# A change to a kernel

A Trainium2 kernel in raw Bass. Each change is traced through the code before it is run; then its result is given, and at the end why.

## The inputs

From the reference program:

~~~python
kernel_name = 'mk_conv_preact_d2_conv_nchw32_r2_99e93e'
_drawn_inputs = setup_inputs
def setup_inputs(seed: int=0):
    np.random.seed(seed)
    _w = jnp.asarray
    def _rec_inputs():
        import jax
        import jax.numpy as jnp
        _gk = jax.random.key(seed)
        x = -0.000125 + 0.9999 * jax.random.normal(jax.random.fold_in(_gk, 1), (16, 32, 128, 128), jnp.float32)
        return x
    x = _rec_inputs()
    def _L0_conv_setup():
        import jax, jax.numpy as jnp
        import numpy as np
        STRIDE = 1
        PADDING = 1
        key = jax.random.key(seed)
        k1, k2 = jax.random.split(key)
        x = jax.random.normal(k1, (16, 32, 128, 128), dtype=jnp.float32)
        weight = jax.random.normal(k2, (32, 32, 3, 3), dtype=jnp.float32) * 0.05
        threshold = jnp.array([0.04], dtype=jnp.float32)
        return {'x': x, 'weight': weight, 'threshold': threshold}
    _L0_conv_all = _L0_conv_setup()
    _L0_conv_in = {k: v for k, v in _L0_conv_all.items() if k in ('weight', 'threshold')}
    del _L0_conv_all
    def _L1_conv_setup():
        import jax, jax.numpy as jnp
        import numpy as np
        BS, CIN, COUT, H, W, K = (16, 32, 32, 112, 112, 5)
        key = jax.random.key(seed)
        k1, k2 = jax.random.split(key)
        img = jax.random.normal(k1, (BS, CIN, H, W), dtype=jnp.float32)
        kernel = jax.random.uniform(k2, (COUT, CIN, K, K), dtype=jnp.float32, minval=-0.1, maxval=0.1)
        bias = jnp.zeros((COUT,), dtype=jnp.float32)
        return {'img': img, 'kernel': kernel, 'bias': bias}
    _L1_conv_all = _L1_conv_setup()
    _L1_conv_in = {k: v for k, v in _L1_conv_all.items() if k in ('kernel', 'bias')}
    del _L1_conv_all
    return {'x': x, 'L0_conv_weight': _L0_conv_in['weight'], 'L0_conv_threshold': _L0_conv_in['threshold'], 'L1_conv_kernel': _L1_conv_in['kernel'], 'L1_conv_bias': _L1_conv_in['bias']}
def setup_inputs(seed=0):
    import zlib
    import numpy as np
    out = dict(_drawn_inputs(seed))
    spreads = {'L1_conv_bias': (0.0, 0.1)}
    factors = {}
    for name, (base, spread) in spreads.items():
        noise = np.random.default_rng([zlib.crc32(name.encode()), seed]).standard_normal(out[name].shape)
        drawn = base * np.exp(spread * noise) if base else spread * noise
        out[name] = jnp.asarray(drawn.astype(out[name].dtype))
    for name, factor in factors.items():
        out[name] = (out[name] * factor).astype(out[name].dtype)
    return out
~~~

## The kernel

This version passes the check below. Parts that the changes do not touch are left out, as marked.

~~~python
from contextlib import ExitStack
import concourse.bass as bass
import concourse.mybir as mybir
F32 = mybir.dt.float32
F16 = mybir.dt.float16
U32 = mybir.dt.uint32
ALU = mybir.AluOpType
ACT = mybir.ActivationFunctionType
AX = mybir.AxisListType
C = 32
Q = 4
P = Q * C
K3, K5 = 3, 5
GROUP = 2
EPS = 1e-5
BANKS = 4
LAG = 3
# ... lines 18 to 24 stand in the diff
    N, _, H, W = x.shape
    HALVES = 2 * N
    STEPS = HALVES + LAG
    PITCH = W + 4
    A = H // (2 * Q * Q)
    R3, R5 = A * Q + K3 - 1, A * Q + K5 - 1
    with ExitStack() as ctx:
        def sbuf(name, shape, dt=F32):
# ... lines 33 to 42 stand in the diff
        x3 = sbuf("x3", [P, R3, PITCH], F16)
        x5_hi = sbuf("x5_hi", [P, R5, PITCH], F16)
        x5_lo = sbuf("x5_lo", [P, R5, PITCH], F16)
        mix = sbuf("mix", [P, P])
        bn_in = sbuf("bn_in", [P, 2, 2, BANKS, 6])
        bn_out = sbuf("bn_out", [P, 2, BANKS, 6])
        mv = sbuf("mv", [P, 2, 2])
# ... lines 50 to 61 left out
        w3 = sbuf("w3", [P, T3, C])
        w5 = sbuf("w5", [P, T5, C])
        w3n = sbuf("w3n", [P, T3, C])
        s3_hi = sbuf("s3_hi", [P, T3, C], F16)
        s3_lo = sbuf("s3_lo", [P, T3, C], F16)
        s3 = sbuf("s3", [P, T3, C], F16)
        s5_hi = sbuf("s5_hi", [P, T5, C], F16)
        s5_lo = sbuf("s5_lo", [P, T5, C], F16)
        s5 = sbuf("s5", [P, T5, C], F16)
# ... lines 71 to 77 left out
        bound = sbuf("bound", [P, 2])
        power = sbuf("power", [P, 2])
        wfac = sbuf("wfac", [P, 2])
        unscale = sbuf("unscale", [P, 2])
        psum = ctx.enter_context(nc.psum_tensor("psum", [P, 8, A * W], F32))
        w3_loaded = sem("w3_loaded")
        w_loaded = sem("w_loaded")
        kept_counted = sem("kept_counted")
        w_bound = sem("w_bound")
        w5_bounded = sem("w5_bounded")
        wchain = sem("wchain")
        ones_set = sem("ones_set")
# ... lines 90 to 99 stand in the diff
        w3b_go = sem("w3b_go")
        bank3_go = sem("bank3_go")
        a5_go = sem("a5_go")
        b5_go = sem("b5_go")
        w5_go = sem("w5_go")
        mean_go = sem("mean_go")
        var_go = sem("var_go")
# ... lines 107 to 114 left out
        mv_ready = sem("mv_ready")
        mv_out = sem("mv_out")
        mv_in = sem("mv_in")
        mix_loaded = sem("mix_loaded")
        hi5_done = sem("hi5_done")
        conv5_out = sem("conv5_out")
        root_ready = sem("root_ready")
        norm1 = sem("norm1")
        norm2 = sem("norm2")
        scaled = sem("scaled")
        mid_made = sem("mid_made")
        bn_x = sem("bn_x")
        bn_mid = sem("bn_mid")
        var_ready = sem("var_ready")
        gstep = sem("gstep")
        out_added = sem("out_added")
        def has3(s):
            return 0 <= s < HALVES
# ... lines 133 to 144 stand in the diff
            return image.rearrange("c (i r j a) w -> r j c i (a w)", i=BANKS, r=2, j=Q)[r, j]
        def band(r, i, halo):
            first = A * Q * (2 * i + r) - halo
            return max(first, 0), min(first + A * Q + 2 * halo, H), max(-first, 0)
        def pad_rows(r, halo):
            return (0, slice(0, halo)) if r == 0 else (Q - 1, slice(A * Q + halo, A * Q + 2 * halo))
        block = ctx.enter_context(nc.Block())
        @block.sync
        def _(sp):
            def load_own(h):
# ... lines 155 to 217 stand in the diff
        @block.gpsimd
        def _(pool):
            for t in (x3, x5_hi, x5_lo):
# ... lines 221 to 233 stand in the diff
            nc.gpsimd.tensor_copy(s5_hi[:, :, :], w5[:, :, :]).then_inc(w5_split, 1)
            pool.wait_ge(w5_split, 2)
            nc.gpsimd.tensor_copy(s5[:, :, :], s5_hi[:, :, :]).then_inc(w5_go, 1)
            nc.gpsimd.tensor_tensor(s5_lo[:, :, :], w5[:, :, :], s5_hi[:, :, :], ALU.subtract).then_inc(w5_split, 1)
            def add_out(k, b):
                pool.wait_ge(conv5_out, BANKS * k + b + 1)
                m = mid[:, k % MID_SLOTS, b, :]
                nc.gpsimd.tensor_tensor(m, m, conv_out[:, b, :], ALU.add).then_inc(out_added, 1)
            for k in range(HALVES):
                for b in range(BANKS):
                    add_out(k, b)
        @block.scalar
        def _(act):
            def take_root(stat):
                act.wait_ge(var_ready, ROOTS.index(stat) + 1)
                at = column(stat[0])
                nc.scalar.activation(root[:, at], gvar[:, at], ACT.Sqrt).then_inc(root_ready, 1)
            def high3(h):
# ... lines 252 to 263 stand in the diff
                    act.wait_ge(out_added, BANKS * (k - 1) + b + 1)
                nc.scalar.activation(conv_out[:, b, :], psum[:, X5_BANK + b, :], ACT.Identity,
                                     bias=bias[:, 0:1], scale=unscale[:, 1:2]).then_inc(conv5_out, 1)
            def weights3(source, part, tokens):
                at, go = ((slice(0, 4), w3a_go), (slice(4, T3), w3b_go))[part]
                nc.scalar.activation(s3[:, at, :], source[:, at, :], ACT.Copy).then_inc(go, tokens)
# ... lines 270 to 281 stand in the diff
            for s in range(STEPS + 1):
                gathered = exchanged(s - 1)
                if has5(s - 1):
                    take_conv5(s - 1 - LAG, 0)
                if has3(s):
                    act.wait_ge(c3_early, 3 * s + 1)
                    weights3(s3_lo, 0, 1)
                if has5(s - 1):
                    take_conv5(s - 1 - LAG, 1)
                if has3(s):
                    act.wait_ge(c3_inner, 3 * s + 1)
                    weights3(s3_lo, 1, 1)
                if has5(s - 1):
                    take_conv5(s - 1 - LAG, 2)
                    take_conv5(s - 1 - LAG, 3)
                if has5(s):
                    act.drain().then_inc(a5_go, 1)
                if has3(s):
                    act.wait_ge(c3_whole, 2 * s + 1)
                    weights3(s3_hi, 0, 2)
                    weights3(s3_hi, 1, 2)
                if gathered:
                    gather_stats(s - 1)
                if has5(s):
                    if s == LAG:
# ... lines 307 to 329 stand in the diff
        def _(dve):
            nc.vector.memset(ones[:, :], 1.0).then_inc(ones_set, 1)
            steps_w = [0]
            steps_g = [0]
            def own_step(ins):
# ... lines 335 to 341 left out
            def largest(w, n):
                nc.vector.tensor_reduce(bound[:, n:n + 1], w[:, :, :].rearrange("p t o -> p (t o)"), AX.X,
                                        ALU.max, apply_absolute_value=True).then_inc(w_bound, 1)
            def power_of_two(n, sums):
                at = slice(n, n + 1)
                dve.wait_ge(w_summed, sums)
                own_step(nc.vector.tensor_scalar(power[:, at], psum[:, X5_BANK + n, 0:1], 2.0 ** -100, None, ALU.max))
                own_step(nc.vector.tensor_scalar(power[:, at].bitcast(U32), power[:, at].bitcast(U32), 0x7F800000, None,
                                                 ALU.bitwise_and))
                own_step(nc.vector.reciprocal(wfac[:, at], power[:, at]))
                own_step(nc.vector.tensor_scalar(wfac[:, at], wfac[:, at], WTOP, None, ALU.mult))
                own_step(nc.vector.tensor_scalar(unscale[:, at], power[:, at], 1.0 / (WTOP * PIX), None, ALU.mult))
            def split_w3():
                own_step(nc.vector.tensor_scalar(w3n[:, :, :], w3n[:, :, :], wfac[:, 0:1], None, ALU.mult))
# ... lines 356 to 358 left out
                nc.vector.tensor_tensor(s3_lo[:, 0:T3 - 1, :], w3n[:, 1:T3, :], s3_hi[:, 0:T3 - 1, :], ALU.subtract)
                nc.vector.tensor_tensor(s3_lo[:, T3 - 1:T3, :], w3n[:, 0:1, :], s3_hi[:, T3 - 1:T3, :], ALU.subtract)
                nc.vector.tensor_copy(s3[:, 4:T3, :], s3_hi[:, 4:T3, :]).then_inc(w3b_go, 1)
            def setup3():
                dve.wait_ge(w3_loaded, 16 * (Q + 1))
                own_step(nc.vector.tensor_reduce(score[:, :], w3[:, :, :], AX.X, ALU.add,
                                                 apply_absolute_value=True))
                own_step(nc.vector.tensor_scalar(small[:, 0:1], thr[:, :], 0.0, None, ALU.max))
                own_step(nc.vector.tensor_scalar(mask[:, :], score[:, :], 1.0 / C, small[:, 0:1], ALU.mult, ALU.subtract))
                own_step(nc.vector.tensor_scalar(mask[:, :], mask[:, :], 0.0, None, ALU.is_gt))
                own_step(nc.vector.tensor_scalar(mask0[:, :], score[:, :], 1.0 / C, 0.0, ALU.mult, ALU.is_gt))
                nc.vector.tensor_reduce(small[:, 1:2], mask[:, :], AX.X, ALU.add).then_inc(kept_counted, 1)
                dve.wait_ge(w_summed, 1)
                own_step(nc.vector.tensor_scalar(small[:, 2:3], psum[:, X5_BANK, 0:1], 1.0 / (Q * C * T3), 0.01,
                                                 ALU.mult, ALU.is_le))
                own_step(nc.vector.scalar_tensor_tensor(mask[:, :], mask0[:, :], small[:, 2:3], mask[:, :], ALU.mult, ALU.max))
                for t in range(T3):
                    ins = nc.vector.tensor_scalar(w3n[:, t, :], w3[:, t, :], mask[:, t:t + 1], None, ALU.mult)
                own_step(ins)
                largest(w3n, 0)
# ... lines 379 to 387 stand in the diff
                    src = bn_in[:, n % 2, :, :, :]
                else:
                    dve.wait_ge(bn_mid, BANKS * 2 * (n + 1))
                    src = bn_out[:, :, :, :]
                ins = nc.vector.bn_aggr(mv[:, 0 if kind == "x" else 1, :], src.rearrange("p r b k -> p (r b k)"))
                if told is not None:
                    ins.then_inc(told, 1)
            def mean_of(stat):
                at, number = column(stat[0]), ROOTS.index(stat)
                dve.wait_ge(mean_mixed, number + 1)
                stat_step(nc.vector.tensor_copy(gmean[:, at], psum[:, X5_BANK, 0:1]))
                stat_step(nc.vector.tensor_tensor(spread[:, :], mv[:, at.start, 0:1], gmean[:, at], ALU.subtract))
                stat_step(nc.vector.tensor_tensor(spread[:, :], spread[:, :], spread[:, :], ALU.mult))
                nc.vector.tensor_tensor(spread[:, :], spread[:, :], mv[:, at.start, 1:2], ALU.add).then_inc(var_go, 1)
            def variance_of(stat):
                dve.wait_ge(var_mixed, ROOTS.index(stat) + 1)
                nc.vector.tensor_scalar(gvar[:, column(stat[0])], psum[:, X5_BANK, 1:2], EPS, None, ALU.add).then_inc(var_ready, 1)
            def group_stats(stat):
                at = column(stat[0])
                means, variances = every_mv[:, :, at.start, 0], every_mv[:, :, at.start, 1]
                nc.vector.scalar_tensor_tensor(product[:, 0, :], variances, 1.0, mix[:, :], ALU.mult, ALU.mult,
                                               accum_out=sums[:, 0, at])
                stat_step(nc.vector.scalar_tensor_tensor(product[:, 1, :], means, 1.0, mix[:, :], ALU.mult, ALU.mult,
                                                         accum_out=gmean[:, at]))
                stat_step(nc.vector.scalar_tensor_tensor(deviation[:, :], means, gmean[:, at], mix[:, :],
                                                         ALU.subtract, ALU.mult))
                stat_step(nc.vector.scalar_tensor_tensor(product[:, 0, :], deviation[:, :], float(Q * GROUP), deviation[:, :],
                                                         ALU.mult, ALU.mult, accum_out=sums[:, 1, at]))
                nc.vector.scalar_tensor_tensor(gvar[:, at], sums[:, 0, at], EPS, sums[:, 1, at],
                                               ALU.add, ALU.add).then_inc(var_ready, 1)
            def scale_of(stat):
                at = column(stat[0])
                dve.wait_ge(root_ready, ROOTS.index(stat) + 1)
                stat_step(nc.vector.reciprocal(rinv[:, at], root[:, at]))
                stat_step(nc.vector.tensor_tensor(newton[:, at], gvar[:, at], rinv[:, at], ALU.mult))
                stat_step(nc.vector.tensor_tensor(newton[:, at], newton[:, at], rinv[:, at], ALU.mult))
                stat_step(nc.vector.tensor_scalar(newton[:, at], newton[:, at], -0.5, 1.5, ALU.mult, ALU.add))
# ... lines 425 to 466 stand in the diff
                scalings += 1
                clear_pad(0, h, scalings)
            def normalize5(k):
                nonlocal scalings
                normalize(1, k)
                scalings += 1
                clear_pad(1, k, scalings)
            setup3()
            scalings = 0
            stats_in(0, range(BANKS))
            stats_in(1, range(BANKS))
            aggregate("x", 0, mean_go)
# ... lines 479 to 521 stand in the diff
                if s > HALVES:
                    dve.drain().then_inc(bank3_go, 1)
# ... lines 524 to 556 stand in the diff
                nc.tensor.matmul(psum[:, bank, 0:1], ones[:, :], src, start=True, stop=True).then_inc(w_summed, 1)
            def tap(w, at, src, t, k, bank, start=False):
                dy, dx = divmod(t, k)
                x0 = 2 - k // 2 + dx
                for i in range(Q):
                    for j in range(Q):
                        ins = nc.tensor.matmul(
                            psum[quad(j), bank + i, :].rearrange("p (a w) -> p a w", a=A), w[quad(i), at, :],
                            src[quad(i), A * j + dy:A * (j + 1) + dy, x0:x0 + W],
                            start=start, stop=True, skip_group_check=True, tile_position=(i * C, j * C))
                return ins
            def first3():
                pe.wait_ge(x3_go, 1)
                pe.wait_ge(bank3_go, 1)
                tap(s3, T3 - 1, x3, 0, K3, X3_BANK, start=True)
            def inner3(visit):
                pe.wait_ge(x3_go, 1)
                pe.wait_ge(w3a_go, 1)
                for t in range(1, T3):
                    if t == 5:
                        pe.wait_ge(w3b_go, 1)
                    ins = tap(s3, t - 1, x3, t, K3, X3_BANK)
                    if t == 2:
                        pe.nop().then_inc(x3_go, -1)
                        pe.reg_add(visit, visit, 1)
# ... lines 582 to 588 left out
            def last3():
                tap(s3, T3 - 1, x3, 0, K3, X3_BANK).then_inc(c3_whole, 1)
            def first5():
                pe.wait_ge(a5_go, 1)
                pe.wait_ge(w5_go, 1)
                tap(s5, 0, x5_hi, 0, K5, X5_BANK, start=True)
            def inner5(visit5):
                pe.wait_ge(w5_go, 1)
                for t in range(1, T5):
                    ins = tap(s5, t, x5_hi, t, K5, X5_BANK)
# ... lines 599 to 603 left out
            def last5():
                tap(s5, 0, x5_hi, 0, K5, X5_BANK).then_inc(a5_whole, 1)
            def low_image(step, visit, visit5):
                pe.wait_ge(b5_go, 1)
                for t in range(T5):
                    ins = tap(s5_hi, t, x5_lo, t, K5, X5_BANK)
# ... lines 610 to 614 left out
                        pe.nop().then_inc(bank3_go, -1)
                    if t == 12:
                        pe.reg_mov(visit, 0)
                    if t == 14:
                        pe.reg_mov(visit5, 0)
# ... lines 620 to 631 stand in the diff
                for _ in range(n):
                    nc.tensor.matmul(psum[:, X5_BANK + 3, 0:P], ones[:, :], ones[:, :], start=True, stop=True)
            pe.wait_ge(ones_set, 1)
            pe.wait_ge(kept_counted, 1)
            over_partitions(X5_BANK, small[:, 1:2])
# ... lines 637 to 646 stand in the diff
            pe.reg_mov(step, 0)
            pe.reg_mov(visit, 0)
            pe.reg_mov(visit5, 0)
            pe.br("lead_first3")
            with nc.body("lead_first3", valid_engines=only):
                first3()
                pe.br("lead_inner3")
            with nc.body("lead_inner3", valid_engines=only):
                inner3(visit)
# ... lines 656 to 675 stand in the diff
                hint = pe.mark_branch_hint_location()
                first3()
                pe.br("inner3")
            with nc.body("inner3", valid_engines=only):
                inner3(visit)
                pe.br_lt(visit, 2, on_true="inner3", on_false="last3")
            with nc.body("last3", valid_engines=only):
                last3()
                pe.br_eq(visit, 3, on_true="inner5", on_false="first5")
            with nc.body("first5", valid_engines=only):
                first5()
                pe.br("inner5")
            with nc.body("inner5", valid_engines=only):
                inner5(visit5)
                pe.br_lt(visit5, 2, on_true="inner3", on_false="no3")
            with nc.body("no3", valid_engines=only):
                pe.br_eq(visit5, ALONE + 1, on_true="inner5", on_false="last5")
            with nc.body("last5", valid_engines=only):
                last5()
                pe.br("low_image")
            with nc.body("low_image", valid_engines=only):
                low_image(step, visit, visit5)
                pe.br_lt(step, HALVES, on_true="first3", on_false="past").branch_hint(hint)
            with nc.body("past", valid_engines=only):
                pe.reg_add(visit5, visit5, ALONE)
                pe.br_lt(step, STEPS, on_true="first5", on_false="all_done")
            nc.switch_bb("all_done")
_INS = ["x", "L0_conv_weight", "L0_conv_threshold", "L1_conv_kernel", "L1_conv_bias"]
def kernel(**inputs):
# ... lines 705 to 709 left out
    for name in _INS:
# ... lines 711 to 714 left out
        args.append(nc.dram_tensor(name + "_dram", a.shape, mybir.dt.from_np(a.dtype), kind="ExternalInput").ap())
    group = (np.arange(P) % C) // GROUP
    mix = (group[:, None] == group[None, :]).astype(np.float32) / (Q * GROUP)
    arrays["mix_dram"] = mix
    args.append(nc.dram_tensor("mix_dram", mix.shape, F32, kind="ExternalInput").ap())
# ... lines 720 to 723 left out
~~~

## The check

Each version is built for the chip and then run in the instruction-level simulator with its race detector on. The run must end, and the outputs must be finite and agree with the reference within bounds. A version can fail by a data race, a semaphore race, a deadlock, NaN or inf, wrong values, a read of memory that it has not written, or a refusal by the build. The simulator fills memory that was never written with NaN and refuses most reads of bytes that still belong to an earlier tile.

## Change 1, to the kernel above

~~~diff
--- before.py
+++ after.py
@@ -18,7 +18,9 @@
 ALONE = 8
 T3, T5 = K3 * K3, K5 * K5
 X3_BANK, X5_BANK = 0, 4
-X_SLOTS, MID_SLOTS = 6, 5
+X_SLOTS, MID_SLOTS = 2, 5
+XB_SLOTS, MB_SLOTS = 6, 3
+PIECES = 2
 PIX = 2.0 ** 7
 WTOP = 2.0 ** 14
 def two_blocks(nc, x, w3_dram, thr_dram, w5_dram, bias_dram, mix_dram, out):
@@ -33,10 +35,9 @@
             return ctx.enter_context(nc.sbuf_tensor(name, shape, dt))
         def sem(name):
             return ctx.enter_context(nc.semaphore(name))
-        mid_dram = nc.dram_tensor("mid_scratch", (N, C, H, W), F32, kind="Internal").ap()
         mv_dram = nc.dram_tensor("mv_scratch", (N, P, 2, 2), F32, kind="Internal").ap()
-        x_bands = sbuf("x_bands", [P, 2, R3, W])
-        mid_bands = sbuf("mid_bands", [P, 2, R5, W])
+        x_bands = sbuf("x_bands", [P, XB_SLOTS, R3, W])
+        mid_bands = sbuf("mid_bands", [P, MB_SLOTS, R5, W])
         x_own = sbuf("x_own", [P, X_SLOTS, BANKS, A * W])
         mid = sbuf("mid", [P, MID_SLOTS, BANKS, A * W])
         conv_out = sbuf("conv_out", [P, BANKS, A * W])
@@ -90,10 +91,9 @@
         zeroed = sem("zeroed")
         w_summed = sem("w_summed")
         w5_split = sem("w5_split")
-        x_bands_in = [sem("x_bands_in0"), sem("x_bands_in1")]
-        mid_bands_in = [sem("mid_bands_in0"), sem("mid_bands_in1")]
+        x_bands_in = [sem(f"x_bands_in{n}") for n in range(XB_SLOTS)]
+        mid_bands_in = [sem(f"mid_bands_in{n}") for n in range(MB_SLOTS)]
         x_own_in = [sem(f"x_own_in{n}") for n in range(X_SLOTS)]
-        mid_stored = [sem("mid_stored0"), sem("mid_stored1")]
         out_stored = [sem(f"out_stored{n}") for n in range(MID_SLOTS)]
         x3_go = sem("x3_go")
         w3a_go = sem("w3a_go")
@@ -133,12 +133,18 @@
         def has5(s):
             return LAG <= s < HALVES + LAG
         def exchanged(s):
+            if s == 2:
+                return [("x", 2)]
             if not (3 <= s < HALVES and s % 2):
                 return []
             return [("mid", s // 2)] + ([("x", (s + 3) // 2)] if (s + 3) // 2 < N else [])
+        def exchange_number(s):
+            return 1 if s == 2 else s // 2 + 1
         def column(kind):
             return slice(0, 1) if kind == "x" else slice(1, 2)
-        ROOTS = [("x", 0), ("x", 1), ("mid", 0), ("x", 2)] + [stat for t in range(HALVES) for stat in exchanged(t)]
+        ROOTS = [("x", 0), ("x", 1), ("mid", 0)] + [stat for t in range(HALVES) for stat in exchanged(t)]
+        MOVES = Q * Q + 2 * Q - 1
+        CLEARED = 3 + XB_SLOTS + 2 * MB_SLOTS
         def quad(q):
             return slice(q * C, (q + 1) * C)
         def own_rows(image, r, j):
@@ -155,63 +161,69 @@
                 for j in range(Q):
                     sp.dma_start(x_own[quad(j), h % X_SLOTS, :, :], own_rows(x[h // 2], h % 2, j),
                                  ).then_inc(x_own_in[h % X_SLOTS], 16)
-            def load_bands(to, h, source, halo, landed):
+            def load_bands(h):
                 for i in range(Q):
-                    y0, y1, at = band(h % 2, i, halo)
-                    sp.dma_start(to[quad(i), h % 2, at:at + y1 - y0, :], source[h // 2][:, y0:y1, :],
-                                 ).then_inc(landed[h % 2], 16)
-            def store_mid(h, banks):
-                for j in range(Q):
-                    sp.dma_start(own_rows(mid_dram[h // 2], h % 2, j)[:, banks, :], mid[quad(j), h % MID_SLOTS, banks, :],
-                                 ).then_inc(mid_stored[h % 2], 16)
+                    y0, y1, at = band(h % 2, i, 1)
+                    sp.dma_start(x_bands[quad(i), h % XB_SLOTS, at:at + y1 - y0, :], x[h // 2][:, y0:y1, :],
+                                 ).then_inc(x_bands_in[h % XB_SLOTS], 16)
+            def move_rows(h, i, j, k, to, rows, at):
+                sp.dma_start(mid_bands[quad(to), k % MB_SLOTS, at:at + rows.stop - rows.start, :],
+                             mid[quad(j), h % MID_SLOTS, i, :].rearrange("p (a w) -> p a w", a=A)[:, rows, :],
+                             ).then_inc(mid_bands_in[k % MB_SLOTS], 16)
+            def move_mid(h):
+                sp.wait_ge(mid_made, PIECES * (h + 1))
+                for i in range(Q):
+                    for j in range(Q):
+                        move_rows(h, i, j, h, i, slice(0, A), 2 + A * j)
+            def move_edges(n):
+                for i in range(Q):
+                    move_rows(2 * n + 1, i, 0, 2 * n, i, slice(0, 2), 2 + A * Q)
+                    if i + 1 < Q:
+                        move_rows(2 * n + 1, i, Q - 1, 2 * n, i + 1, slice(A - 2, A), 0)
+                for i in range(Q):
+                    move_rows(2 * n, i, Q - 1, 2 * n + 1, i, slice(A - 2, A), 0)
+                    if i:
+                        move_rows(2 * n, i, 0, 2 * n + 1, i - 1, slice(0, 2), 2 + A * Q)
             for q in range(Q):
                 sp.dma_start(w3[quad(q), :, :], w3_dram.rearrange("i a b o -> i (a b) o")).then_inc(w3_loaded, 16)
             sp.dma_start(thr[:, :], thr_dram.rearrange("(a o) -> a o", a=1).to_broadcast([P, 1])).then_inc(w3_loaded, 16)
+            load_bands(0)
+            load_bands(1)
+            sp.dma_start(mix[:, :], mix_dram).then_inc(mix_loaded, 16)
+            load_bands(2)
+            load_bands(3)
             load_own(0)
-            load_own(1)
-            sp.dma_start(mix[:, :], mix_dram).then_inc(mix_loaded, 16)
-            load_bands(x_bands, 0, x, 1, x_bands_in)
             for q in range(Q):
                 sp.dma_start(w5[quad(q), :, :], w5_dram.rearrange("i a b o -> i (a b) o")).then_inc(w_loaded, 16)
                 sp.dma_start(bias[quad(q), :], bias_dram.rearrange("(o a) -> o a", a=1)).then_inc(w_loaded, 16)
+            load_own(1)
+            load_bands(4)
+            move_mid(0)
             load_own(2)
-            load_bands(x_bands, 1, x, 1, x_bands_in)
-            for h in range(3, X_SLOTS):
-                load_own(h)
-            for s in range(STEPS + 1):
-                if s >= 2 and s % 2 == 0 and s - 2 < HALVES:
-                    k = s - 2
-                    for r in range(2):
-                        sp.wait_ge(mid_stored[r], 16 * Q * (k // 2 + 2))
-                    if k >= 2:
-                        sp.wait_ge(norm2, k)
-                    load_bands(mid_bands, k, mid_dram, 2, mid_bands_in)
-                    if s == 2:
-                        load_bands(mid_bands, 1, mid_dram, 2, mid_bands_in)
-                        load_own(X_SLOTS)
-                        load_own(X_SLOTS + 1)
+            move_mid(1)
+            move_edges(0)
+            load_bands(5)
+            load_bands(6)
+            load_own(3)
+            move_mid(2)
+            load_bands(7)
+            load_own(4)
+            load_bands(8)
+            for s in range(LAG, STEPS + 1):
                 if has5(s - 1):
                     k = s - 1 - LAG
                     sp.wait_ge(out_added, BANKS * (k + 1))
                     for j in range(Q):
                         sp.dma_start(own_rows(out[k // 2], k % 2, j), mid[quad(j), k % MID_SLOTS, :, :],
                                      ).then_inc(out_stored[k % MID_SLOTS], 16)
-                if has3(s + 2):
+                if has3(s + XB_SLOTS):
                     sp.wait_ge(norm1, s + 2)
-                    load_bands(x_bands, s + 2, x, 1, x_bands_in)
-                if s >= 4 and s % 2 == 0 and s - 1 < HALVES:
-                    sp.wait_ge(norm2, s - 1)
-                    load_bands(mid_bands, s - 1, mid_dram, 2, mid_bands_in)
+                    load_bands(s + XB_SLOTS)
                 if has3(s):
-                    if s < 2:
-                        sp.wait_ge(mid_made, BANKS * s + 2)
-                        store_mid(s, slice(0, 2))
-                        sp.wait_ge(mid_made, BANKS * (s + 1))
-                        store_mid(s, slice(2, BANKS))
-                    else:
-                        sp.wait_ge(mid_made, BANKS * (s + 1))
-                        store_mid(s, slice(0, BANKS))
-                    if s >= 2 and has3(s + X_SLOTS):
+                    move_mid(s)
+                    if s % 2:
+                        move_edges(s // 2)
+                    if has3(s + X_SLOTS):
                         load_own(s + X_SLOTS)
             for n in range(MID_SLOTS):
                 sp.wait_ge(out_stored[n], 16 * Q * len(range(n, HALVES, MID_SLOTS)))
@@ -221,13 +233,18 @@
                 nc.gpsimd.memset(t[:, :, 0:2], 0.0)
                 nc.gpsimd.memset(t[:, :, PITCH - 2:PITCH], 0.0).then_inc(zeroed, 1)
             cleared = 3
-            for r in range(2):
-                for t, halo in ((x_bands, 1), (mid_bands, 2)):
+            for n in range(XB_SLOTS):
+                pool.wait_ge(zeroed, cleared)
+                q, at = pad_rows(n % 2, 1)
+                nc.gpsimd.memset(x_bands[quad(q), n, at, :], 0.0).then_inc(zeroed, 1)
+                cleared += 1
+            for n in range(MB_SLOTS):
+                for r in range(2):
                     pool.wait_ge(zeroed, cleared)
-                    q, at = pad_rows(r, halo)
-                    nc.gpsimd.memset(t[quad(q), r, at, :], 0.0).then_inc(zeroed, 1)
+                    q, at = pad_rows(r, 2)
+                    nc.gpsimd.memset(mid_bands[quad(q), n, at, :], 0.0).then_inc(zeroed, 1)
                     cleared += 1
-            pool.wait_ge(zeroed, cleared)
+            pool.wait_ge(zeroed, CLEARED)
             pool.wait_ge(w5_bounded, 1)
             nc.gpsimd.tensor_scalar(w5[:, :, :], w5[:, :, :], wfac[:, 1:2], None, ALU.mult).then_inc(w5_split, 1)
             pool.wait_ge(w5_split, 1)
@@ -252,12 +269,12 @@
                 act.wait_ge(norm1, h + 1)
                 if h:
                     act.wait_ge(c3_whole, 2 * h)
-                nc.scalar.activation(x3[:, :, 2:2 + W], x_bands[:, h % 2, :, :], ACT.Copy).then_inc(x3_go, 2)
+                nc.scalar.activation(x3[:, :, 2:2 + W], x_bands[:, h % XB_SLOTS, :, :], ACT.Copy).then_inc(x3_go, 2)
             def high5(k):
                 act.wait_ge(norm2, k + 1)
                 if k:
                     act.wait_ge(a5_whole, k)
-                nc.scalar.activation(x5_hi[:, :, 2:2 + W], mid_bands[:, k % 2, :, :], ACT.Copy).then_inc(hi5_done, 1)
+                nc.scalar.activation(x5_hi[:, :, 2:2 + W], mid_bands[:, k % MB_SLOTS, :, :], ACT.Copy).then_inc(hi5_done, 1)
             def take_conv5(k, b):
                 act.wait_ge(b5_whole, k + 1)
                 if k:
@@ -270,12 +287,14 @@
             def weights5(source):
                 nc.scalar.activation(s5[:, :, :], source[:, :, :], ACT.Copy).then_inc(w5_go, 1)
             def spread_stats(s):
-                act.wait_ge(mv_ready, s // 2)
-                act.dma_start(mv_dram[s // 2], mv[:, :, :]).then_inc(mv_out, 16)
+                e = exchange_number(s)
+                act.wait_ge(mv_ready, e)
+                act.dma_start(mv_dram[e - 1], mv[:, :, :]).then_inc(mv_out, 16)
             def gather_stats(s):
-                act.wait_ge(mv_out, 16 * (s // 2))
+                e = exchange_number(s)
+                act.wait_ge(mv_out, 16 * e)
                 act.dma_start(every_mv[:, :, :, :].rearrange("p q k v -> p (q k v)"),
-                              mv_dram[s // 2:s // 2 + 1].rearrange("a q k v -> a (q k v)").to_broadcast([P, 4 * P]),
+                              mv_dram[e - 1:e].rearrange("a q k v -> a (q k v)").to_broadcast([P, 4 * P]),
                               ).then_inc(mv_in, 16)
             take_root(("x", 0))
             high3(0)
@@ -307,23 +326,21 @@
                         act.wait_ge(w5_split, 3)
                     act.wait_ge(a5_inner, 2 * (s - LAG) + 1)
                     weights5(s5_lo)
-                if s == 1:
+                if gathered:
+                    take_root(gathered[0])
+                if s == 2:
+                    take_root(("mid", 0))
+                if has3(s + 1):
+                    high3(s + 1)
+                if s == 0:
                     take_root(("x", 1))
-                    high3(2)
-                    take_root(("mid", 0))
-                elif has3(s + 1):
-                    high3(s + 1)
                 if has5(s):
                     act.wait_ge(a5_whole, s - LAG + 1)
                     weights5(s5_hi)
-                if gathered:
-                    take_root(gathered[0])
                 if has5(s + 1):
                     high5(s + 1 - LAG)
                 if len(gathered) > 1:
                     take_root(gathered[1])
-                if s == 2:
-                    take_root(("x", 2))
                 if exchanged(s):
                     spread_stats(s)
         @block.vector
@@ -379,9 +396,10 @@
                 power_of_two(0, 2)
                 split_w3()
             def stats_in(h, banks):
-                dve.wait_ge(x_own_in[h % X_SLOTS], 16 * Q * (h // X_SLOTS + 1))
+                dve.wait_ge(x_bands_in[h % XB_SLOTS], 16 * Q * (h // XB_SLOTS + 1))
                 for b in banks:
-                    nc.vector.bn_stats(bn_in[:, h // 2 % 2, h % 2, b, :], x_own[:, h % X_SLOTS, b, :]).then_inc(bn_x, 1)
+                    rows = x_bands[:, h % XB_SLOTS, 1 + A * b:1 + A * (b + 1), :]
+                    nc.vector.bn_stats(bn_in[:, h // 2 % 2, h % 2, b, :], rows.rearrange("p a w -> p (a w)")).then_inc(bn_x, 1)
             def aggregate(kind, n, told=None):
                 if kind == "x":
                     dve.wait_ge(bn_x, BANKS * 2 * (n + 1))
@@ -425,42 +443,44 @@
                 stat_step(nc.vector.scalar_tensor_tensor(gscale[:, at], rinv[:, at], PIX, newton[:, at],
                                                          ALU.mult, ALU.mult))
             def normalize(which, h):
-                t, landed = ((x_bands, x_bands_in), (mid_bands, mid_bands_in))[which]
-                dve.wait_ge(landed[h % 2], 16 * Q * (h // 2 + 1))
-                v = t[:, h % 2, :, :]
+                t, slots, landed, each = ((x_bands, XB_SLOTS, x_bands_in, Q), (mid_bands, MB_SLOTS, mid_bands_in, MOVES))[which]
+                dve.wait_ge(landed[h % slots], 16 * each * (h // slots + 1))
+                v = t[:, h % slots, :, :]
                 nc.vector.tensor_scalar(v, v, gmean[:, which:which + 1], gscale[:, which:which + 1],
                                         ALU.subtract, ALU.mult).then_inc(scaled, 1)
             def clear_pad(which, h, done):
                 dve.wait_ge(scaled, done)
-                t, counted = ((x_bands, norm1), (mid_bands, norm2))[which]
+                t, slots, counted = ((x_bands, XB_SLOTS, norm1), (mid_bands, MB_SLOTS, norm2))[which]
                 q, at = pad_rows(h % 2, which + 1)
-                nc.vector.memset(t[quad(q), h % 2, at, :], 0.0).then_inc(counted, 1)
+                nc.vector.memset(t[quad(q), h % slots, at, :], 0.0).then_inc(counted, 1)
             def low3(h):
                 dve.wait_ge(norm1, h + 1)
                 dve.wait_ge(c3_whole, 2 * h + 1)
                 at = x3[:, :, 2:2 + W]
-                nc.vector.tensor_tensor(at, x_bands[:, h % 2, :, :], at, ALU.subtract).then_inc(x3_go, 1)
+                nc.vector.tensor_tensor(at, x_bands[:, h % XB_SLOTS, :, :], at, ALU.subtract).then_inc(x3_go, 1)
             def low5(k):
                 dve.wait_ge(norm2, k + 1)
                 dve.wait_ge(hi5_done, k + 1)
                 if k:
                     dve.wait_ge(b5_whole, k)
-                nc.vector.tensor_tensor(x5_lo[:, :, 2:2 + W], mid_bands[:, k % 2, :, :], x5_hi[:, :, 2:2 + W],
+                nc.vector.tensor_tensor(x5_lo[:, :, 2:2 + W], mid_bands[:, k % MB_SLOTS, :, :], x5_hi[:, :, 2:2 + W],
                                         ALU.subtract).then_inc(b5_go, 1)
-            def stats_mid(h, b):
-                dve.wait_ge(mid_made, BANKS * h + b + 1)
-                nc.vector.bn_stats(bn_out[:, h % 2, b, :], mid[:, h % MID_SLOTS, b, :]).then_inc(bn_mid, 1)
             def take_conv3(h):
                 if h >= MID_SLOTS:
                     dve.wait_ge(out_stored[h % MID_SLOTS], 16 * Q * (h // MID_SLOTS))
+                dve.wait_ge(x_own_in[h % X_SLOTS], 16 * Q * (h // X_SLOTS + 1))
                 dve.wait_ge(c3_whole, 2 * h + 2)
-                for b in range(BANKS):
-                    nc.vector.scalar_tensor_tensor(mid[:, h % MID_SLOTS, b, :], psum[:, X3_BANK + b, :], unscale[:, 0:1],
-                                                   x_own[:, h % X_SLOTS, b, :], ALU.mult, ALU.add).then_inc(mid_made, 1)
+                each = BANKS // PIECES
+                for p in range(PIECES):
+                    at = slice(each * p, each * (p + 1))
+                    nc.vector.scalar_tensor_tensor(mid[:, h % MID_SLOTS, at, :],
+                                                   psum[:, X3_BANK + at.start:X3_BANK + at.stop, :], unscale[:, 0:1],
+                                                   x_own[:, h % X_SLOTS, at, :], ALU.mult, ALU.add).then_inc(mid_made, 1)
                 dve.drain().then_inc(bank3_go, 1)
             def stats_out(h):
                 for b in range(BANKS):
-                    stats_mid(h, b)
+                    dve.wait_ge(mid_made, PIECES * h + b * PIECES // BANKS + 1)
+                    nc.vector.bn_stats(bn_out[:, h % 2, b, :], mid[:, h % MID_SLOTS, b, :]).then_inc(bn_mid, 1)
             def normalize3(h):
                 nonlocal scalings
                 normalize(0, h)
@@ -479,43 +499,39 @@
             mean_of(("x", 0))
             variance_of(("x", 0))
             scale_of(("x", 0))
-            dve.wait_ge(zeroed, 7)
+            dve.wait_ge(zeroed, CLEARED)
             normalize3(0)
             dve.drain().then_inc(bank3_go, 1)
+            stats_in(2, range(BANKS))
+            stats_in(3, range(BANKS))
+            aggregate("x", 1, mean_go)
+            low3(0)
+            normalize3(1)
+            mean_of(("x", 1))
+            take_conv3(0)
+            variance_of(("x", 1))
+            scale_of(("x", 1))
+            stats_out(0)
             dve.wait_ge(w_loaded, 16 * 2 * Q)
             largest(w5, 1)
-            stats_in(2, range(BANKS))
+            low3(1)
+            normalize3(2)
             power_of_two(1, 3)
             nc.vector.memset(carrier[:, 0:1], 0.0).then_inc(w5_bounded, 1)
-            low3(0)
-            normalize3(1)
-            stats_in(3, range(BANKS))
-            aggregate("x", 1, mean_go)
-            take_conv3(0)
-            stats_out(0)
-            stats_in(4, range(BANKS))
-            low3(1)
-            stats_in(5, range(BANKS))
             take_conv3(1)
-            mean_of(("x", 1))
             stats_out(1)
-            variance_of(("x", 1))
             aggregate("mid", 0, mean_go)
-            scale_of(("x", 1))
             mean_of(("mid", 0))
-            normalize3(2)
-            variance_of(("mid", 0))
-            aggregate("x", 2, mean_go)
-            scale_of(("mid", 0))
             low3(2)
             normalize3(3)
+            variance_of(("mid", 0))
+            scale_of(("mid", 0))
             normalize5(0)
             take_conv3(2)
-            mean_of(("x", 2))
             stats_out(2)
-            variance_of(("x", 2))
-            stats_in(6, range(BANKS))
-            scale_of(("x", 2))
+            stats_in(4, range(BANKS))
+            stats_in(5, range(BANKS))
+            aggregate("x", 2, mv_ready)
             dve.wait_ge(mix_loaded, 16)
             for s in range(LAG, STEPS):
                 gathered = exchanged(s - 1)
@@ -524,33 +540,38 @@
                 low5(s - LAG)
                 if has3(s):
                     low3(s)
+                if s == LAG:
+                    dve.wait_ge(mv_in, 16)
+                    group_stats(("x", 2))
+                    scale_of(("x", 2))
                 if has3(s + 1):
                     normalize3(s + 1)
-                if has5(s + 1) and not gathered:
+                if has5(s + 1) and s % 2:
+                    normalize5(s + 1 - LAG)
+                if s == LAG:
+                    stats_in(6, range(BANKS))
+                if gathered and s > LAG:
+                    dve.wait_ge(mv_in, 16 * exchange_number(s - 1))
+                    group_stats(gathered[0])
+                    scale_of(gathered[0])
+                if has3(s):
+                    take_conv3(s)
+                if has5(s + 1) and not s % 2:
                     normalize5(s + 1 - LAG)
                 if has3(s):
-                    take_conv3(s)
                     stats_out(s)
-                if gathered:
-                    dve.wait_ge(mv_in, 16 * ((s - 1) // 2))
-                    group_stats(gathered[0])
-                    if has3(s + 4):
-                        stats_in(s + 4, range(0, 2))
-                    scale_of(gathered[0])
-                    normalize5(s + 1 - LAG)
-                    if len(gathered) > 1:
-                        group_stats(gathered[1])
-                    if has3(s + 4):
-                        stats_in(s + 4, range(2, BANKS))
-                    if len(gathered) > 1:
-                        scale_of(gathered[1])
-                elif has3(s):
-                    if has3(s + 4):
-                        aggregate("mid", s // 2)
-                        stats_in(s + 4, range(BANKS))
+                if s == LAG:
+                    stats_in(7, range(BANKS))
+                if exchanged(s):
+                    aggregate("mid", s // 2, None if len(exchanged(s)) > 1 else mv_ready)
+                    if len(exchanged(s)) > 1:
                         aggregate("x", (s + 3) // 2, mv_ready)
-                    else:
-                        aggregate("mid", s // 2, mv_ready)
+                if len(gathered) > 1:
+                    group_stats(gathered[1])
+                if has3(s + 5):
+                    stats_in(s + 5, range(BANKS))
+                if len(gathered) > 1:
+                    scale_of(gathered[1])
         @block.tensor
         def _(pe):
             def over_partitions(bank, src):
@@ -620,12 +641,12 @@
                     if t == 16:
                         pe.reg_add(step, step, 1)
                 ins.then_inc(b5_whole, 1)
-            def mix_group(stat):
-                at, number = column(stat[0]), ROOTS.index(stat)
-                pe.wait_ge(mean_go, number + 1)
-                nc.tensor.matmul(psum[:, X5_BANK, 0:1], mix[:, :], mv[:, at.start, 0:1], start=True, stop=True,
+            def mix_mean(stat):
+                pe.wait_ge(mean_go, ROOTS.index(stat) + 1)
+                nc.tensor.matmul(psum[:, X5_BANK, 0:1], mix[:, :], mv[:, column(stat[0]).start, 0:1], start=True, stop=True,
                                  ).then_inc(mean_mixed, 1)
-                pe.wait_ge(var_go, number + 1)
+            def mix_variance(stat):
+                pe.wait_ge(var_go, ROOTS.index(stat) + 1)
                 nc.tensor.matmul(psum[:, X5_BANK, 1:2], mix[:, :], spread[:, 0:1], start=True, stop=True,
                                  ).then_inc(var_mixed, 1)
             def keep_warm(n):
@@ -637,10 +658,9 @@
             pe.wait_ge(w_bound, 1)
             over_partitions(X5_BANK, bound[:, 0:1])
             pe.wait_ge(mix_loaded, 16)
-            mix_group(("x", 0))
-            keep_warm(8)
-            pe.wait_ge(w_bound, 2)
-            over_partitions(X5_BANK + 1, bound[:, 1:2])
+            mix_mean(("x", 0))
+            mix_variance(("x", 0))
+            keep_warm(11)
             pe.wait_ge(w3b_go, 1)
             only = [pe.engine]
             step, visit, visit5 = (pe.alloc_register(name) for name in ("step", "visit3", "visit5"))
@@ -656,20 +676,36 @@
                 pe.br_lt(visit, 2, on_true="lead_inner3", on_false="lead_last3")
             with nc.body("lead_last3", valid_engines=only):
                 last3()
-                pe.br_lt(visit, 3, on_true="lead_inner3", on_false="lead_mix")
-            with nc.body("lead_mix", valid_engines=only):
+                pe.br_lt(visit, 3, on_true="lead_low", on_false="lead_next")
+            with nc.body("lead_low", valid_engines=only):
+                pe.br_eq(step, 0, on_true="lead_low0", on_false="lead_low12")
+            with nc.body("lead_low12", valid_engines=only):
+                pe.br_eq(step, 1, on_true="lead_low1", on_false="lead_low2")
+            with nc.body("lead_low2", valid_engines=only):
+                mix_mean(("mid", 0))
+                mix_variance(("mid", 0))
+                keep_warm(6)
+                pe.br("lead_inner3")
+            with nc.body("lead_low1", valid_engines=only):
+                pe.wait_ge(w_bound, 2)
+                over_partitions(X5_BANK + 1, bound[:, 1:2])
+                keep_warm(6)
+                pe.br("lead_inner3")
+            with nc.body("lead_low0", valid_engines=only):
+                mix_mean(("x", 1))
+                keep_warm(6)
+                pe.br("lead_inner3")
+            with nc.body("lead_next", valid_engines=only):
                 pe.nop().then_inc(bank3_go, -1)
                 pe.reg_mov(visit, 0)
                 pe.reg_add(step, step, 1)
-                pe.br_lt(step, 2, on_true="lead_first3", on_false="lead_mix2")
-            with nc.body("lead_mix2", valid_engines=only):
-                pe.br_eq(step, LAG, on_true="lead_end", on_false="lead_mix3")
-            with nc.body("lead_mix3", valid_engines=only):
-                mix_group(("x", 1))
-                mix_group(("mid", 0))
+                pe.br_eq(step, 1, on_true="lead_mix", on_false="lead_more")
+            with nc.body("lead_mix", valid_engines=only):
+                mix_variance(("x", 1))
                 pe.br("lead_first3")
+            with nc.body("lead_more", valid_engines=only):
+                pe.br_lt(step, LAG, on_true="lead_first3", on_false="lead_end")
             nc.switch_bb("lead_end")
-            mix_group(("x", 2))
             pe.addr_align(256, offset=0, max_nops=0)
             pe.br("first3")
             with nc.body("first3", valid_engines=only):
~~~

### Trace

1. The hunks in order, with N=16, HALVES=32, LAG=3, STEPS=35, A=4, R3=18, R5=20.
 - Constants: X_SLOTS 6→2; new XB_SLOTS 6, MB_SLOTS 3, PIECES 2.
 - Buffers: `mid_dram` goes; `x_bands` has 6 slots and `mid_bands` 3.
 - Semaphores: `x_bands_in` and `mid_bands_in` per slot; `mid_stored` goes.
 - `exchanged(2)` gives ("x",2); `exchange_number`, ROOTS, MOVES=23 and CLEARED=15 are set.
 - SP: SBUF-to-SBUF moves replace the DRAM round trip; loads are reordered.
 - Pool: pad memsets per slot.
 - ACT: slot moduli, exchange numbers, order of roots.
 - DVE: `stats_in` reads `x_bands`; conv3 is taken in two two-bank pieces; schedule reordered.
 - PE: `mix_group` is split and placed in new lead blocks.

2. Space in bytes per partition. `x_bands` 55296, `mid_bands` 30720, `x_own` 16384, `mid` 40960, `conv_out` 8192, x3 and x5 pair 15312: 166864. Weights printed are 5504+6528; statistics and small tiles are a few KiB. That is near 182 KiB against about 208 usable. It fits.

3. Are the moves geometrically right? Half r holds image row ((2i+r)·4+j)·4+a on quad j, bank i. Band quad i starts at row 16(2i+r)−2, so own rows land at 2+4j, as `2 + A * j`. For half 2n the lower halo of quad i is half 2n+1, bank i, j=0, a=0..1, at 18; the upper halo of quad i+1 is j=3, a=2..3, at 0. For half 2n+1 the upper halo is half 2n, bank i, j=3; the lower halo of quad i−1 is bank i, j=0. All match. Counts are 16+4+3=23 for each parity, equal to MOVES. Both sides have shape [32, rows, 128], with partition in dim 0.

4. Pads with three slots: parity alternates per slot, so k=0 in slot 0 has pad quad 0 rows 0:2, and k=3 has quad 3 rows 18:20. Is a pad read before it is written? Pool zeroes both for every slot. The count is 3+6+6=15=CLEARED, and DVE waits `zeroed, CLEARED` before `normalize3(0)`, hence before any `mid_made`, so moves cannot meet the memsets. Later the pad holds finite old data, is scaled, and then `clear_pad` zeroes it. `x_bands` loads avoid pad rows: r=0, i=0 writes rows 1..17.

5. Can a move overwrite a live `mid_bands` slot? `move_mid(h)` waits only `mid_made >= 2(h+1)`. The slot's last user is k=h−3, read by `high5` and `low5(h-3)`. DVE issues `low5(s - LAG)` before `take_conv3(s)` in step s=h, and `low5` waits `hi5_done`. So h=3: `low5(0)` precedes `take_conv3(3)`. DVE is strict FIFO by the Trainium skill's TensorE page, and PSUM pieces follow the read. Edges for 2n and 2n+1 come after `mid_made` of 2n+1, later still.

6. Is the source `mid` changed in place while an edge move still reads it? `add_out(2n)` follows `conv5_out`, and `normalize5(2n)` does not wait for edges from 2n into slot 2n+1. ACT takes conv5 of 2n in iteration 2n+4; iteration 2n+3 had `high5(2n+1)`, which waits `norm2 >= 2n+2`, set after DVE waited all 23 moves of 2n+1. For 2n=30, iteration 33 has has5(34), so `high5(31)` is there. Ordered throughout. Moves out of an odd half are all waited by its own and its partner's normalization.

7. `x_bands` reuse: load 6 goes into slot 0 after `move_mid(1)` (`mid_made` 4), and `low3(0)` precedes `take_conv3(0)`. Loads 7 and 8 follow `mid_made` 6, after `low3(1)` and `low3(2)`. In the loop, s=3 waits `norm1 >= 5` for load 9: `normalize3(4)` follows `low3(3)`. Each `low3` implies the ACT read ended, through `c3_whole`. Statistics must read before the in-place scaling: halves 2,3 are read in the lead, 4,5 at its end, 6,7 in s=3, then s+5. Scaling h comes after the aggregate that waited `bn_x`. Rows 1..16 are the own rows; the quadrant split differs from before but the mix averages over quadrants with equal counts.

8. `x_own` with two slots: load h+2 follows `move_mid(h)`, which waits both pieces. Prologue loads 0..4, the loop at s=3 loads 5. `take_conv3` waits 64(h//2+1). The two-bank operand has one PSUM input, which is legal; the skill says one instruction may read multiple PSUM banks. `stats_out` thresholds 2h+1,2h+1,2h+2,2h+2 fit.

9. Statistics counts. ROOTS is x0, x1, mid0, x2, mid1, x3, ... DVE produces `var_ready` in that order, and ACT takes roots in that order: x1 at s=0, mid0 at s=2, x2 at s=3, then mid1 and x3 at s=4. Exchange numbers are 1 (s=2), 2 (s=3), 3 (s=5), up to 16 (s=31); `mv_dram[15]` is the last row. Is `mv` overwritten under the outgoing DMA? Aggregation at s=3 follows DVE's `wait_ge(mv_in, 16)`; at s=5 it follows the wait for 32 in s=4. `every_mv` is refilled only after ACT waited the roots of the previous exchange. x2 is set before `normalize3(4)`, x3 after `normalize3(5)`; mid1 after `normalize5(1)` and before `normalize5(2)`.
 `bn_x`: aggregate x3 needs 32, and halves 6 and 7 are done in s=3; x4 at s=5 needs 40, with 8 and 9 done at s=3 and 4.

10. PE lead against DVE. Step 0: two passes, `last3` (`c3_whole` 1), `lead_low0` waits `mean_go` 2, already raised by `aggregate("x", 1, mean_go)` ahead of `low3(0)`. DVE `mean_of` gives `var_go` 2, then `take_conv3(0)` needs the third pass, fed by `low3(0)`. `lead_next` makes step 1, and `lead_mix` finds `var_go` 2; then `variance_of`.
 Step 1: `lead_low1` waits `w_bound` 2, raised before `low3(1)`; `power_of_two(1, 3)` meets the third sum.
 Step 2: DVE waits `mean_mixed` 3 in `mean_of(("mid", 0))`, before `low3(2)`. PE reaches `lead_low2` after two high passes, which need `high3(2)` (`norm1` 3, done) and the bank token of `take_conv3(1)`, done. No cycle. Step 3 goes to `lead_end`.

11. PSUM banks: mean and variance use bank 4, w5's sum bank 5, `keep_warm` bank 7, conv3 banks 0..3. DVE reads of bank 4 precede each next mean or variance write by PE through `mean_go` and `var_go`. `first5` waits `a5_go`, after ACT took mid0's root, so `variance_of` has read. Bank 5 closes through `w5_go`, after `w5_bounded`. The extra matmuls do not touch the has_written bits of banks 0..3.

12. Steady deadlock: ACT iteration 4 waits mid1's root after `a5_inner`; DVE gives it after `low3(4)` and `normalize3(5)`, neither needing later ACT work. `normalize5(2)` at s=4 needs edges from SP iteration 3, which needs `norm1` 5 and `mid_made` 8, both from DVE step 3. `take_conv3(5)` needs the store of half 0, SP iteration 4, from ACT iteration 4. Tail: s=32 computes mid15 then `normalize5(30)`, s=33 `normalize5(31)`. All close.

13. The riskiest access is the edge move reading `mid` of an even half ahead of the in-place add; `act.wait_ge(norm2, k + 1)` in `high5` closes it. Nothing found stands as a fault; `stat_step` and some PE increments are left out. The forecast is a pass.

Verdict before the run: it passes the check (chance of passing: 83 in 100).

### Result

The version passed the check. It also gave the right result on a Trainium2 chip.

## Why change 1 passed

A near version failed with a data race:

~~~text
RaceCondition: Serialization hazard (Pool instruction with Q7 core 6 writing SBUF partitions 96-111 then Pool instruction with Q7 core 0 writing SBUF partitions 96-111): the earlier instruction is Pool instruction #10 and engine Pool is only synchronized with Pool instructions through #4 when the current instruction issues; two Q7 cores both reading, or both writing, the same 16 SBUF partitions at the same time can corrupt data and hang the Pool engine (seen on trn2 hardware). Make the Pool engine wait for the earlier instruction's completion before it issues the current one.
Earlier instruction:
[cut]
~~~

From that version to this one:

~~~diff
--- before.py
+++ after.py
@@ -233,11 +233,16 @@
                 nc.gpsimd.memset(t[:, :, 0:2], 0.0)
                 nc.gpsimd.memset(t[:, :, PITCH - 2:PITCH], 0.0).then_inc(zeroed, 1)
+            cleared = 3
             for n in range(XB_SLOTS):
+                pool.wait_ge(zeroed, cleared)
                 q, at = pad_rows(n % 2, 1)
                 nc.gpsimd.memset(x_bands[quad(q), n, at, :], 0.0).then_inc(zeroed, 1)
+                cleared += 1
             for n in range(MB_SLOTS):
                 for r in range(2):
+                    pool.wait_ge(zeroed, cleared)
                     q, at = pad_rows(r, 2)
                     nc.gpsimd.memset(mid_bands[quad(q), n, at, :], 0.0).then_inc(zeroed, 1)
+                    cleared += 1
             pool.wait_ge(zeroed, CLEARED)
             pool.wait_ge(w5_bounded, 1)
~~~

The easiest place to break is the Pool pad clearing, which grows from four memsets to 12 on alternating quadrants. The six memsets before it, on `x3`, `x5_hi` and `x5_lo`, start at partition 0, so core 6 writes partitions 96-111. A pad with `pad_rows(1, ...)` lies in quad 3 and starts at partition 96; with cores counted from the start partition, core 0 writes 96-111. The bytes differ, but the message's rule concerns two cores on the same 16 partitions. The Trainium skill's GPSIMD page also says consecutive Pool instructions are no barrier between cores, though its stated danger is stale reads.

The line that keeps this right is `pool.wait_ge(zeroed, cleared)` before every pad memset, with `cleared` starting at 3 and stepping to the `CLEARED` total, 3 + 6 + 6 = 15. The near version lacks those waits and its `cleared` counting. Its run stopped on core 6, then core 0, writing 96-111, with Pool synchronized only through #4. The pair is likely the last full-height memset and the first quad-3 `x_bands` memset; the printed message does not name them. The kernel before the change had the same wait in its four-memset loop.

The trace in hindsight. The forecast was right, but the trace did not see the risk the near version exposes. Step 4 used the zeroing only for the total, "3+6+6=15=CLEARED", and for DVE's wait; it never examined Pool against Pool or cited `pool.wait_ge(zeroed, cleared)`. Step 13 named the edge move as riskiest; its closing line, `act.wait_ge(norm2, k + 1)`, does order it.

The recounted space, 23 moves, exchange numbers and root order hold. Step 13 admits that `stat_step` and some PE increments are left out; the passing run settles in the simulator the doubts about their ordering and the lead's deadlock, and the reported chip run gave the right result.

To carry over. When a change adds GpSimd memsets whose start partitions differ, check that each waits for the completion of earlier ones touching the same 16 partitions through another core, even where the bytes are disjoint.
